# A change to a kernel

A Trainium2 kernel in raw Bass. Each change is traced through the code before it is run; then its result is given, and at the end why.

## The inputs

From the reference program:

~~~python
kernel_name = 'mk_dlrm_tower_d1_rec_r8_0ae9fb'
~~~

The reference program's inputs, by name, type and shape:

~~~text
dense_ctx: float32 [1024, 16]
ids: int32 [1024, 39]
tbl_0: float32 [12500, 16]
tbl_1: float32 [12500, 16]
tbl_2: float32 [1000, 16]
tbl_3: float32 [1000, 16]
tbl_4: float32 [12500, 16]
tbl_5: float32 [1250, 16]
tbl_6: float32 [125000, 16]
tbl_7: float32 [1250, 16]
tbl_8: float32 [1250, 16]
tbl_9: float32 [12500, 16]
tbl_10: float32 [1250, 16]
tbl_11: float32 [125000, 16]
tbl_12: float32 [125000, 16]
tbl_13: float32 [1000, 16]
tbl_14: float32 [12500, 16]
tbl_15: float32 [1250, 16]
tbl_16: float32 [1000, 16]
tbl_17: float32 [12500, 16]
tbl_18: float32 [1000, 16]
tbl_19: float32 [1250, 16]
tbl_20: float32 [12500, 16]
tbl_21: float32 [125000, 16]
tbl_22: float32 [1000, 16]
tbl_23: float32 [1000, 16]
tbl_24: float32 [125000, 16]
tbl_25: float32 [1250, 16]
tbl_26: float32 [125000, 16]
tbl_27: float32 [125000, 16]
tbl_28: float32 [1000, 16]
tbl_29: float32 [12500, 16]
tbl_30: float32 [12500, 16]
tbl_31: float32 [12500, 16]
tbl_32: float32 [1000, 16]
tbl_33: float32 [125000, 16]
tbl_34: float32 [12500, 16]
tbl_35: float32 [1000, 16]
tbl_36: float32 [12500, 16]
tbl_37: float32 [12500, 16]
tbl_38: float32 [12500, 16]
W_top1: float32 [400, 512]
b_top1: float32 [512]
W_top2: float32 [512, 256]
b_top2: float32 [256]
W_top3: float32 [256, 1]
L0_rec_W0: float32 [128, 1521]
L0_rec_b0: float32 [128]
L0_rec_W1: float32 [128, 4992]
L0_rec_b1: float32 [128]
L0_rec_W2: float32 [128, 4992]
L0_rec_b2: float32 [128]
~~~

## The kernel

This version passes the check below. Parts that the changes do not touch are left out, as marked.

~~~python
import concourse.bass as bass
from concourse import mybir
from contextlib import ExitStack
FIELDS, D, H = 39, 16, 128
P = 128
TABLES = FIELDS
def build_tower(nc, dense_ctx, ids, tables, W_top1, b_top1, W_top2, b_top2, W_top3, W0, b0, W1, b1, W2, b2, out):
    f32, f32r, i32 = mybir.dt.float32, mybir.dt.float32r, mybir.dt.int32
    ALU = mybir.AluOpType
    ACT = mybir.ActivationFunctionType
    AX = mybir.AxisListType
    BATCH = ids.shape[0]
    CHUNKS = BATCH // P
    COLS = D * P
    HALF = COLS // 2
    SHIFTS = FIELDS // 2 + 1
    WRAPPED = FIELDS + SHIFTS - 1
    TURNED = max(WRAPPED, P // 2 + 1)
    PER_TILE = P // FIELDS
    PAIR_TILES = -(-SHIFTS // PER_TILE)
    SHIFTS_OF = [min(PER_TILE, SHIFTS - PER_TILE * t) for t in range(PAIR_TILES)]
    ROWS_OF = [n * FIELDS for n in SHIFTS_OF]
    FIRST_SLOTS = 4
    BANK = 512
    GROUP = BANK // H
    GROUPS = -(-FIELDS // GROUP)
    TILES = 2 * PAIR_TILES
    TILE = [(half, t) for half in range(2) for t in range(PAIR_TILES)]
    SLOT_BEFORE = [16 * sum(SHIFTS_OF[TILE[k][1]] for k in range(i % 2, i, 2)) for i in range(TILES + 2)]
    RING = 4
    U_HALVES = 2
    U_ROWS = P // U_HALVES
    SAMPLES_PER_G = U_ROWS // D
    G_GROUPS = U_ROWS // SAMPLES_PER_G
    GCOLS = FIELDS + 1
    G_COLS = SAMPLES_PER_G * GCOLS
    G_AT_ONCE = 2
    G_ROUNDS = G_GROUPS // G_AT_ONCE
    MATMULS_PER_ROUND = G_AT_ONCE * U_HALVES
    M1, M2 = W_top1.shape[1], W_top2.shape[1]
    DENSE = dense_ctx.shape[1]
    DENSE_AT = 64
    ACT_GROUPS = [(0, 2, 4, 5, 7, 9) for d in range(D)]
    WIDTH = [min(GROUP, FIELDS - GROUP * g) for g in range(GROUPS)]
    ACT_BEFORE = [[sum(WIDTH[h] for h in range(g) if h in ACT_GROUPS[d]) for g in range(GROUPS + 1)]
                  for d in range(D)]
    DVE_BEFORE = [[sum(WIDTH[:g]) - ACT_BEFORE[d][g] for g in range(GROUPS + 1)] for d in range(D)]
    TERMS = [ACT_BEFORE[d][GROUPS] + 2 for d in range(D)]
    SUM_AFTER = {1: (0,), 3: (1,), 6: (2, 3)}
    SUM_PARTS = 4
    SUM_WIDTH = H // SUM_PARTS
    def scaled(c, d, g):
        if d < 0:
            c, d = c - 1, d + D
        return (sum(len(a) for a in ACT_GROUPS) * c + sum(len(a) for a in ACT_GROUPS[:d])
                + sum(h <= g for h in ACT_GROUPS[d]))
    def summed(c, d, fields):
        if d < 0:
            c, d = c - 1, d + D
        return sum(v[GROUPS] for v in DVE_BEFORE) * c + sum(v[GROUPS] for v in DVE_BEFORE[:d]) + fields
    TWO_AT = (6, 9)
    Z2_SLICES, Z2_FROM, Z2_AT_ONCE = (0, 1, 2), 4, 2
    DENSE_SLICE = 2
    H1_SLICE, H1_AT = 3, (6, 7, 8, 9)
    H2_SLICE = 4
    Y_SLICE, Y_AT = 5, 7
    COPY_SLICE, CUR_FROM, MOVE_SLICE = 2, 4, 5
    X0T_SLICES = (6, 7)
    G_FIRST = 8
    def tile_made(c, d, layer1, following):
        if d < PAIR_TILES - 1:
            return (c, PAIR_TILES + 1 + d) if layer1 else None
        if d < D // 2:
            return None
        return (c + 1, d - D // 2) if following else None
    def tile_multiplied(c, d, layer1, following):
        if d < PAIR_TILES:
            return (c, PAIR_TILES + d) if layer1 else None
        if d <= D // 2:
            return None
        return (c + 1, d - D // 2 - 1) if following else None
# ... lines 82 to 85 left out
    MID, MOVE_MID, HI_MID = 3, 2, 5
    MADE_MID, LO_MID = 1, 7
    GATHERS = (3, 3, 3, 3, 3, 0, 6, 5, 1, 1, 2, 2, 1, 2, 1, 3)
    INDEX_SLICE = 6
    LATE = sum(GATHERS[:INDEX_SLICE])
    assert sum(GATHERS) == FIELDS
    X2_WRITES = {13: 0, 2: 1, 6: 2}
    X2_LAST_AFTER, X0_AFTER = 9, 11
    X2_SLOTS = 8
    QUARTERS = 4
    ctx = ExitStack()
    with ctx:
        def sb(name, shape, dt=f32):
            return ctx.enter_context(nc.sbuf_tensor(name, shape, dt))
        def sem(name):
            return ctx.enter_context(nc.semaphore(name))
# ... lines 102 to 129 left out
        dense_t = x0_wide[dense_rows, M1:M1 + P]
# ... lines 131 to 140 left out
        g_t = sb("g_t", [P, GCOLS, P])
        z0_part = sb("z0_part", [P, P])
        z0 = sb("z0", [P, 2, P])
        dense_raw = sb("dense_raw", [P, DENSE])
        y_sb = sb("y_sb", [P, CHUNKS])
        z2_sb = g_t[:, 0, :]
# ... lines 147 to 152 left out
        ring = ctx.enter_context(nc.psum_tensor("ring", [P, RING, BANK], f32))
        l0_ps = ctx.enter_context(nc.psum_tensor("l0_ps", [P, HALF], f32))
        side = ctx.enter_context(nc.psum_tensor("side", [P, 2, BANK], f32))
        def pair_slot(chunk, i):
            if isinstance(chunk, int) and chunk == 0 and i < PAIR_TILES:
                s = i % FIRST_SLOTS
                count = sum(16 * SHIFTS_OF[k] for k in range(s, i + 1, FIRST_SLOTS))
                return pairs[:, s, :] if s < 2 else more_pairs[:, s - 2, :], pair_in[s], count
            s = i % 2
            return (pairs[:, s, :], pair_in[s],
                    loads(chunk, s) + SLOT_BEFORE[i] + 16 * SHIFTS_OF[TILE[i][1]])
        def loads(chunk, s):
            elsewhere = sum(16 * SHIFTS_OF[i] for i in range(PAIR_TILES) if i % 2 == s and i % FIRST_SLOTS >= 2)
            return SLOT_BEFORE[TILES + s] * chunk - elsewhere
        y_dram = out.rearrange("(c p) o -> p (c o)", p=P)
        x2_dram = nc.dram_tensor("x2_scratch", [U_HALVES, D, SAMPLES_PER_G, G_GROUPS, H], f32, kind="Internal").ap()
        x0_dram = nc.dram_tensor("x0_scratch", [P, D, FIELDS], f32, kind="Internal").ap()
        w0_in, w1_in, w2_in, ids_in, dense_in, small_in, top_in = (
            sem(n) for n in ("w0_in", "w1_in", "w2_in", "ids_in", "dense_in", "small_in", "top_in"))
# ... lines 172 to 177 left out
        x0t_ps, x0t_ready = sem("x0t_ps"), sem("x0t_ready")
# ... lines 179 to 181 left out
        x1_hi_ready, x1_lo_ready, z0_summed, z0_ready = (
            sem("x1_hi_ready"), sem("x1_lo_ready"), sem("z0_summed"), sem("z0_ready"))
# ... lines 184 to 187 left out
        dense_ps, dense_ready = sem("dense_ps"), sem("dense_ready")
        x0_out, blocks_in, g_ps, g_ready = sem("x0_out"), sem("blocks_in"), sem("g_ps"), sem("g_ready")
        z2_ps, z2_ready, h1_ps, h1_ready, h2_ps, h2_ready, y_ps, y_ready, y_out = (
            sem(n) for n in ("z2_ps", "z2_ready", "h1_ps", "h1_ready", "h2_ps", "h2_ready", "y_ps", "y_ready",
                             "y_out"))
        block = ctx.enter_context(nc.Block())
        def twos(ap):
            return ap.rearrange("p (a b) -> p a b", b=2)
        def term(d, t):
            return terms[:, d % 2, :, t, :]
        def scale_of(j, d):
            return e_mid[:, j, d:d + 1] if d < CUR_FROM else e_cur[:, d, j:j + 1]
        def after(eng, semaphore, count):
            if not isinstance(count, int) or count > 0:
                eng.wait_ge(semaphore, count)
        def steps(eng, step, unrolled=False):
            step(-1, 1, layer1=False, following=True, previous=False, mlp=False, gathers=True)
            step(0, 0, layer1=True, following=True, previous=False, mlp=False, gathers=True)
            step(1, 1, layer1=True, following=True, previous=True, mlp=False, gathers=True)
            if unrolled:
                for c in range(2, CHUNKS - 2):
                    step(c, c % 2, layer1=True, following=True, previous=True, mlp=True, gathers=True)
            else:
                with eng.Fori(2, CHUNKS - 3, 2) as c:
                    step(c, 0, layer1=True, following=True, previous=True, mlp=True, gathers=True)
                    step(c + 1, 1, layer1=True, following=True, previous=True, mlp=True, gathers=True)
            step(CHUNKS - 2, 0, layer1=True, following=True, previous=True, mlp=True, gathers=False)
            step(CHUNKS - 1, 1, layer1=True, following=False, previous=True, mlp=True, gathers=False)
            step(CHUNKS, 0, layer1=False, following=False, previous=True, mlp=True, gathers=False)
            step(CHUNKS + 1, 1, layer1=False, following=False, previous=False, mlp=True, gathers=False)
        def halves(c, layer1, following):
            return [(1, c)] * layer1 + [(0, c + 1)] * following
        SETUP_W1, SETUP_W2 = GROUPS, GROUPS
        SETUP_V = -(-PAIR_TILES // 4)
        SETUP = SETUP_V + SETUP_W1 + SETUP_W2
        @block.sync
        def _(sp):
# ... lines 225 to 237 left out
                sp.dma_start(btop2[:, :], b_top2.rearrange("(t p) -> p t", p=P)).then_inc(top_in, 16)
            sp.wait_ge(setup_ps, SETUP - SETUP_W2)
            sp.dma_start(w12_raw, W2).then_inc(w2_in, 16)
            def step(c, odd, layer1, following, previous, mlp, gathers):
                def pair_tile(chunk, i):
                    half, t = TILE[i]
                    products, loaded, _ = pair_slot(chunk, i)
                    if isinstance(chunk, int) and chunk == 0 and i < PAIR_TILES:
                        after(sp, pair_lo, i - FIRST_SLOTS + 1)
                        after(sp, v_made, 1)
                    else:
                        after(sp, pair_lo, TILES * chunk + i - 1)
                    for n in range(SHIFTS_OF[t]):
                        s = PER_TILE * t + n
                        sp.dma_start(products[n * FIELDS:(n + 1) * FIELDS, :],
                                     x0_t[s:s + FIELDS, half * HALF:(half + 1) * HALF]).then_inc(loaded, 16)
                def rep(chunk, half):
                    after(sp, x0t_ready, 4 * chunk + 2 * half + 2)
                    after(sp, pair_made, PAIR_TILES * (2 * chunk + half))
                    for n in range(PER_TILE):
                        sp.dma_start(x0_rep[n * FIELDS:(n + 1) * FIELDS, :],
                                     x0_t[0:FIELDS, half * HALF:(half + 1) * HALF]).then_inc(rep_in, 16)
                def x2_write(chunk, q):
                    n = D // QUARTERS
                    after(sp, x2_done, D * chunk + n * (q + 1))
                    after(sp, x2_in, 16 * chunk)
                    x = n * q % X2_SLOTS
                    for u in range(U_HALVES):
                        sp.dma_start(x2_dram[u, n * q:n * (q + 1), :, :, :].rearrange("d v g h -> (v g) d h"),
                                     x2_s[U_ROWS * u:U_ROWS * (u + 1), x:x + n, :]).then_inc(x2_out[q % 2], 16)
                def x2_back():
                    x2_write(c - 1, QUARTERS - 1)
                    for i in range(2):
                        after(sp, x2_out[i], 64 * c)
                    after(sp, g_ps, U_HALVES * G_GROUPS * (c - 1))
                    sp.dma_start(x2_r[:, :, :],
                                 x2_dram.rearrange("u d v g h -> (u d v) g h")).then_inc(x2_in, 16)
                def x0_write():
                    after(sp, e_cur_ready, c + 1)
                    after(sp, blocks_in, 16 * U_HALVES * SAMPLES_PER_G * c)
                    sp.dma_start(x0_dram, e_cur).then_inc(x0_out, 16)
                def blocks_back():
                    after(sp, x0_out, 16 * c)
                    after(sp, g_ps, U_HALVES * G_GROUPS * (c - 1))
                    for u in range(U_HALVES):
                        for v in range(SAMPLES_PER_G):
                            b = U_ROWS * u + G_GROUPS * v
                            sp.dma_start(
                                blocks[U_ROWS * u + v:U_ROWS * (u + 1):SAMPLES_PER_G, :, v, 0:FIELDS],
                                x0_dram[b:b + G_GROUPS, :, :].rearrange("g d f -> d g f")).then_inc(blocks_in, 16)
                if mlp:
                    after(sp, dense_ps, c - 2)
                    sp.dma_start(dense_raw[:, :], dense_ctx[bass.ds((c - 2) * P, P), :]).then_inc(dense_in, 16)
                if previous and not layer1:
                    blocks_back()
                    x2_back()
                if layer1:
                    for i in range(PAIR_TILES + 1, TILES):
                        pair_tile(c, i)
                        if previous and i == X2_LAST_AFTER:
                            x2_back()
                            blocks_back()
                        if i == X0_AFTER:
                            x0_write()
                        if following and i in X2_WRITES:
                            x2_write(c, X2_WRITES[i])
                if following:
# ... lines 305 to 309 left out
                        pair_tile(c + 1, i)
                        if layer1 and i in X2_WRITES:
                            x2_write(c, X2_WRITES[i])
                    rep(c + 1, 1)
                    pair_tile(c + 1, PAIR_TILES)
                if layer1 and not following:
                    for q in range(QUARTERS - 1):
                        x2_write(c, q)
            steps(sp, step, unrolled=True)
            for c0, c1 in ((0, CHUNKS - 1), (CHUNKS - 1, CHUNKS)):
                sp.wait_ge(y_ready, c1)
                with nc.allow_non_contiguous_dma(reason="a thousand words off the partitions"):
                    sp.dma_start(y_dram[:, c0:c1], y_sb[:, c0:c1]).then_inc(y_out, 16)
            sp.wait_ge(y_out, 32)
            for i in range(2):
# ... lines 325 to 327 left out
        def _(pool):
            def gather(chunk, f):
                nc.gpsimd.indirect_dma_start(
                    e_in[:, f, :], None, tables[f], bass.IndirectOffsetOnAxis(ap=idx[:, f:f + 1], axis=0)
                ).then_inc(gathered, 16)
# ... lines 333 to 339 left out
            pool.wait_ge(idx_ready, 1)
            for f in range(FIELDS):
                gather(0, f)
            def step(c, odd, layer1, following, previous, mlp, gathers):
                def next_index():
                    pool.wait_ge(gathered, 16 * FIELDS * (c + 2))
                    nc.gpsimd.tensor_copy(idx[:, :], ids_sb[:, c + 2, :]).then_inc(idx_ready, 1)
                    pool.wait_ge(idx_ready, c + 3)
                    pool.wait_ge(e_mid_ready, c + 2)
                def multiply_pairs(chunk, i):
                    half, t = TILE[i]
                    n = TILES * chunk + i
                    rows = ROWS_OF[t]
                    products, loaded, count = pair_slot(chunk, i)
                    if isinstance(chunk, int) and chunk == 0 and i == PAIR_TILES + 1:
                        pool.wait_ge(pair_made, n)
                    after(pool, rep_in, 16 * PER_TILE * (2 * chunk + half + 1))
                    after(pool, loaded, count)
                    nc.gpsimd.tensor_tensor(products[0:rows, :], x0_rep[0:rows, :], products[0:rows, :],
                                            ALU.mult).then_inc(pair_made, 1)
                def lower_pairs(chunk, i):
                    n = TILES * chunk + i
                    rows = ROWS_OF[TILE[i][1]]
                    if isinstance(chunk, int) and chunk == 0 and i == PAIR_TILES + 1:
                        pool.wait_ge(pair_lo, n)
                    after(pool, pair_hi, n + 1)
                    after(pool, pair_used, n - 1)
                    nc.gpsimd.tensor_tensor(pairs_lo[0:rows, i % 2, :], pair_slot(chunk, i)[0][0:rows, :],
                                            pairs_hi[0:rows, i % 2, :].bitcast(f32),
                                            ALU.subtract).then_inc(pair_lo, 1)
                for d in range(D):
                    made = tile_made(c, d, layer1, following) if layer1 else None
                    if made:
                        multiply_pairs(*made)
                    if layer1 and following and d < INDEX_SLICE:
                        for f in range(FIELDS - LATE + sum(GATHERS[:d]), FIELDS - LATE + sum(GATHERS[:d + 1])):
                            gather(c + 1, f)
                    if gathers and d == INDEX_SLICE - 1:
                        next_index()
                    if gathers and d >= INDEX_SLICE:
                        for f in range(sum(GATHERS[INDEX_SLICE:d]), sum(GATHERS[INDEX_SLICE:d + 1])):
                            gather(c + 2, f)
                    if made:
                        lower_pairs(*made)
            steps(pool, step)
        @block.scalar
        def _(act):
            def setup_copy(batch, dst, rows, width):
                act.wait_ge(setup_ps, batch + 1)
                nc.scalar.activation(dst, ring[0:rows, batch % RING, 0:width], ACT.Copy).then_inc(setup_hi, 1)
# ... lines 390 to 400 left out
                    n = min(BANK, FIELDS * H - BANK * q)
                    setup_copy(batch, dst[:, BANK * q:BANK * q + n], P, n)
                    batch += 1
            def step(c, odd, layer1, following, previous, mlp, gathers):
                def x1_half(chunk, half):
                    after(act, pair_used, PAIR_TILES * (2 * chunk + half + 1))
                    after(act, y_group, GROUPS * (D * (chunk - 1) + D // 2 * (half + 1)))
                    nc.scalar.activation(x1_hi[:, half * HALF:(half + 1) * HALF], l0_ps[:, :], ACT.Identity,
                                         bias=b0_col[:, 0:1]).then_inc(x1_hi_ready, 1)
                def move_x0(d):
                    if following and d == MOVE_SLICE:
                        after(act, gathered, 16 * FIELDS * (c + 2))
                        after(act, x0t_ps, 4 * (c + 1))
                        after(act, e_cur_ready, c + 1)
                        if layer1:
                            act.wait_ge(dve_unit, summed(c, CUR_FROM, 0))
                        nc.scalar.activation(e_mid[:, 0:FIELDS, :], e_in[:, :, :], ACT.Copy)
                        nc.scalar.activation(e_mid[:, FIELDS:WRAPPED, :], e_in[:, 0:WRAPPED - FIELDS, :],
                                             ACT.Copy).then_inc(e_mid_ready, 1)
                    if layer1 and d == COPY_SLICE:
                        after(act, dve_unit, summed(c, 0, 0))
                        after(act, x0_out, 16 * c)
                        nc.scalar.activation(e_cur, e_mid[:, 0:FIELDS, :].rearrange("p f d -> p d f"),
                                             ACT.Copy).then_inc(e_cur_ready, 1)
                def pair_upper(d):
                    made = tile_made(c, d, layer1, following)
                    if made:
                        chunk, i = made
                        n = TILES * chunk + i
                        rows = ROWS_OF[TILE[i][1]]
                        after(act, pair_made, n + 1)
                        after(act, pair_used, n - 1)
                        nc.scalar.activation(pairs_hi[0:rows, i % 2, :], pair_slot(chunk, i)[0][0:rows, :],
                                             ACT.Copy).then_inc(pair_hi, 1)
                def evacuate_g(chunk, r):
                    after(act, g_ps, MATMULS_PER_ROUND * (G_ROUNDS * chunk + r + 1))
                    after(act, y_ps, chunk)
                    for u in range(U_HALVES):
                        to = g_t[:, :, U_ROWS * u:U_ROWS * (u + 1)].rearrange("p j (v g) -> p j v g", g=G_GROUPS)
                        nc.scalar.activation(
                            to[:, :, :, G_AT_ONCE * r:G_AT_ONCE * (r + 1)],
                            side[:, u, 0:G_AT_ONCE * G_COLS].rearrange("p (g v j) -> p j v g", j=GCOLS,
                                                                       v=SAMPLES_PER_G),
                            ACT.Copy).then_inc(g_ready, 1)
                def side_work(d):
                    e = d - 1
                    if following and e in X0T_SLICES:
                        for q in range(2 * X0T_SLICES.index(e), 2 * X0T_SLICES.index(e) + 2):
                            after(act, x0t_ps, 4 * (c + 1) + q + 1)
                            for s in range(2):
                                if layer1:
                                    after(act, pair_in[s], loads(c + 1, s))
                            after(act, rep_in, 16 * PER_TILE * 2 * (c + 1))
                            nc.scalar.activation(x0_t[:, q * BANK:(q + 1) * BANK], side[0:WRAPPED, q % 2, :],
                                                 ACT.Copy).then_inc(x0t_ready, 1)
                    if mlp and e < 0:
                        evacuate_g(c - 2, G_ROUNDS - 1)
                    if previous and G_FIRST <= e:
                        evacuate_g(c - 1, e - G_FIRST)
                    if mlp and e == Z2_SLICES[-1]:
                        after(act, z2_ps, c - 1)
                        nc.scalar.activation(z2_sb, side[:, 0, 0:P], ACT.Identity,
                                             bias=b2_sum[:, 0:1]).then_inc(z2_ready, 1)
                    if mlp and e == DENSE_SLICE:
                        after(act, dense_ps, c - 1)
                        nc.scalar.activation(dense_t, side[0:DENSE, 1, 0:P], ACT.Copy).then_inc(dense_ready, 1)
                    if mlp and e == H1_SLICE:
                        after(act, h1_ps, c - 1)
                        for m in range(M1 // P):
                            last = nc.scalar.activation(h1_sb[:, m, :], side[:, 1, m * P:(m + 1) * P], ACT.Relu,
                                                        bias=btop1[:, m:m + 1])
                        last.then_inc(h1_ready, 1)
                    if mlp and e == H2_SLICE:
                        after(act, h2_ps, c - 1)
                        for m in range(M2 // P):
                            last = nc.scalar.activation(h2_sb[:, m, :], side[:, 0, m * P:(m + 1) * P], ACT.Relu,
                                                        bias=btop2[:, m:m + 1])
                        last.then_inc(h2_ready, 1)
                    if mlp and e == Y_SLICE:
                        after(act, y_ps, c - 1)
                        nc.scalar.activation(y_sb[:, bass.ds(c - 2, 1)], side[:, 1, 0:1], ACT.Copy).then_inc(y_ready, 1)
                for d in range(D):
                    if not layer1:
                        move_x0(d)
                        side_work(d)
                        if following and d == X0T_SLICES[0] + 1:
                            act.wait_ge(x0t_ready, 2)
                            for n in range(PER_TILE):
                                act.dma_start(x0_rep[n * FIELDS:(n + 1) * FIELDS, :],
# ... lines 490 to 526 left out
        def _(dve):
# ... lines 528 to 564 left out
                nc.vector.tensor_tensor(w1_lo[:, BANK * q:BANK * q + n], ring[:, batch % RING, 0:n],
                                        w1_hi[:, BANK * q:BANK * q + n].bitcast(f32),
                                        ALU.subtract).then_inc(setup_lo, 1)
            def step(c, odd, layer1, following, previous, mlp, gathers):
                def x1_lower(chunk, half):
                    x = slice(half * HALF, (half + 1) * HALF)
                    after(dve, x1_hi_ready, 2 * chunk + half + 1)
                    nc.vector.scalar_tensor_tensor(out=x1_lo[:, x], in0=l0_ps[:, :], scalar=b0_col[:, 0:1],
                                                   in1=x1_hi[:, x].bitcast(f32), op0=ALU.add,
                                                   op1=ALU.subtract).then_inc(x1_lo_ready, 1)
                def z0_half(chunk, half, slot):
                    if half == 1:
                        after(dve, h1_ps, chunk - 1)
                    dst = z0_part[:, :] if half == 0 else z0[:, slot, :]
                    nc.vector.tensor_reduce(dst, l0_ps[:, :].rearrange("p (d b) -> p b d", b=P),
                                            AX.X, ALU.add).then_inc(z0_summed, 1)
                    if half == 1:
                        after(dve, z0_summed, 2 * chunk + 2)
                        nc.vector.scalar_tensor_tensor(out=dst, in0=z0_part[:, :], scalar=b0_sum[:, 0:1],
                                                       in1=dst, op0=ALU.add, op1=ALU.add).then_inc(z0_ready, 1)
# ... lines 585 to 620 left out
                def side_work(d, g):
                    for half, chunk in halves(c, layer1, following):
                        if (d, g) == X1_LO_AT[half]:
                            x1_lower(chunk, half)
                        if (d, g) == Z0_AT[half]:
                            z0_half(chunk, half, odd)
                    if not layer1:
                        first_pairs(d, g)
# ... lines 629 to 669 left out
        def _(pe):
            pe.wait_ge(consts_made, 1)
            batch = 0
            def bank_free(batch):
                after(pe, setup_hi, batch - RING + 1)
                after(pe, setup_lo, min(batch - RING + 1, SETUP_V + SETUP_W1))
# ... lines 676 to 691 left out
                                                   w12_raw[:, j * H:(j + 1) * H], ident[:, :])
                    last.then_inc(setup_ps, 1)
                    batch += 1
            def step(c, odd, layer1, following, previous, mlp, gathers):
                def layer0(chunk, i, x):
                    half, t = TILE[i]
                    rows = ROWS_OF[t]
                    n = 2 * chunk + half
                    if x == 0:
                        if t == 0:
                            after(pe, x1_hi_ready, n)
                            after(pe, x1_lo_ready, n)
                            after(pe, z0_summed, n)
                        after(pe, pair_lo, TILES * chunk + i + 1)
                    p_hi, p_lo = pairs_hi[0:rows, i % 2, x:x + BANK], pairs_lo[0:rows, i % 2, x:x + BANK]
                    acc = l0_ps[:, x:x + BANK]
                    nc.tensor.matmul(acc, v_hi[0:rows, t, :], p_hi, start=(t == 0), stop=False)
                    nc.tensor.matmul(acc, v_lo[0:rows, t, :], p_hi, start=False, stop=False)
                    last = nc.tensor.matmul(acc, v_hi[0:rows, t, :], p_lo, start=False, stop=(t == PAIR_TILES - 1))
                    if x:
                        last.then_inc(pair_used, 1)
                def side_work(d, g):
                    if mlp and d in Z2_SLICES:
                        j0 = Z2_AT_ONCE * (GROUPS * Z2_SLICES.index(d) + g - Z2_FROM)
                        if j0 == 0:
                            after(pe, g_ready, U_HALVES * G_ROUNDS * (c - 1))
                        for j in range(max(j0, 0), min(j0 + Z2_AT_ONCE, FIELDS)):
                            last = nc.tensor.matmul(side[:, 0, 0:P], w2_t[:, j * H:(j + 1) * H], g_t[:, j, :],
                                                    start=(j == 0), stop=(j == FIELDS - 1))
                            if j == FIELDS - 1:
                                last.then_inc(z2_ps, 1)
                    if mlp and d == DENSE_SLICE and g == GROUPS - 1:
                        after(pe, dense_in, 16 * (c - 1))
                        after(pe, g_ready, U_HALVES * G_ROUNDS * (c - 1))
                        nc.tensor.transpose(side[0:DENSE, 1, 0:P], dense_raw[:, :], ident[:, :]).then_inc(dense_ps, 1)
                    if mlp and d == H1_SLICE and g in H1_AT:
                        m = H1_AT.index(g)
                        if m == 0:
                            after(pe, z2_ready, c - 1)
                            after(pe, z0_ready, c - 1)
                            after(pe, dense_ready, c - 1)
                        for k, z in enumerate((z0[:, odd, :], g_t[:, FIELDS, :], z2_sb, dense_t)):
                            w = wdense if k == 3 else wtop1[:, k, :]
                            last = nc.tensor.matmul(side[:, 1, m * P:(m + 1) * P], w[:, m * P:(m + 1) * P], z,
                                                    start=(k == 0), stop=(k == 3))
                        if m == M1 // P - 1:
                            last.then_inc(h1_ps, 1)
                    if mlp and d == H2_SLICE and g in TWO_AT:
                        after(pe, h1_ready, c - 1)
                        m = TWO_AT.index(g)
                        for k in range(M1 // P):
                            last = nc.tensor.matmul(side[:, 0, m * P:(m + 1) * P],
                                                    wtop2[:, k, m * P:(m + 1) * P], h1_sb[:, k, :],
                                                    start=(k == 0), stop=(k == M1 // P - 1))
                        if m == M2 // P - 1:
                            last.then_inc(h2_ps, 1)
                    if mlp and d == Y_SLICE and g == Y_AT:
                        after(pe, h2_ready, c - 1)
                        for k in range(M2 // P):
                            last = nc.tensor.matmul(side[:, 1, 0:1], h2_sb[:, k, :], wtop3[:, k:k + 1],
                                                    start=(k == 0), stop=(k == M2 // P - 1))
                        last.then_inc(y_ps, 1)
                    if following and d in X0T_SLICES and g in TWO_AT:
                        q = 2 * X0T_SLICES.index(d) + TWO_AT.index(g)
                        if q == 0:
                            after(pe, h2_ready, c - 1)
                            after(pe, y_ready, c - 1)
                            after(pe, g_ready, U_HALVES * G_ROUNDS * (c - 1))
                            after(pe, e_mid_ready, c + 2)
                        after(pe, x0t_ready, 4 * (c + 1) + q - 1)
                        for i in range(4):
                            last = nc.tensor.transpose(side[0:TURNED, q % 2, i * P:(i + 1) * P],
                                                       e_both[:, 0:TURNED, 4 * q + i], ident[:, :])
                        last.then_inc(x0t_ps, 1)
                    if previous and G_FIRST <= d and g in TWO_AT:
                        r = d - G_FIRST
                        i = TWO_AT.index(g)
                        if r == 0 and i == 0:
                            if following:
                                after(pe, x0t_ready, 4 * (c + 2))
                            after(pe, h2_ready, c - 1)
                            after(pe, y_ready, c - 1)
                            after(pe, x2_in, 16 * c)
                            after(pe, blocks_in, 16 * U_HALVES * SAMPLES_PER_G * c)
                            pe.wait_ge(own_made, 3)
                        if r and i == 0:
                            after(pe, g_ready, U_HALVES * (G_ROUNDS * (c - 1) + r))
                        n = G_AT_ONCE * r + i
                        for u in range(U_HALVES):
                            p = slice(U_ROWS * u, U_ROWS * (u + 1))
                            nc.tensor.matmul(side[:, u, G_COLS * i:G_COLS * (i + 1)], x2_r[p, n, :],
                                             blocks[p, n, :, :].rearrange("p v j -> p (v j)"),
                                             start=True, stop=True).then_inc(g_ps, 1)
                    used = tile_multiplied(c, d, layer1, following)
                    if used and g in L0_AT[d]:
# ... lines 787 to 813 left out
_TABLES = [f"tbl_{f}" for f in range(TABLES)]
_INS = (["dense_ctx", "ids"] + _TABLES + ["W_top1", "b_top1", "W_top2", "b_top2", "W_top3"]
        + [f"L0_rec_{kind}{layer}" for layer in range(3) for kind in "Wb"])
def kernel(**inputs):
# ... lines 818 to 823 left out
    for name in _INS:
        a = _np.ascontiguousarray(inputs[name])
        arrays[f"in_{name}"] = a
        aps[name] = nc.dram_tensor(f"in_{name}", a.shape, _mybir.dt.from_np(a.dtype), kind="ExternalInput").ap()
    batch = arrays["in_ids"].shape[0]
    out = nc.dram_tensor("out_y", (batch, 1), _mybir.dt.float32, kind="ExternalOutput").ap()
# ... lines 830 to 834 left out
~~~

## The check

Each version is built for the chip and then run in the instruction-level simulator with its race detector on. The run must end, and the outputs must be finite and agree with the reference within bounds. A version can fail by a data race, a semaphore race, a deadlock, NaN or inf, wrong values, a read of memory that it has not written, or a refusal by the build. The simulator fills memory that was never written with NaN and refuses most reads of bytes that still belong to an earlier tile.

## Change 1, to the kernel above

~~~diff
--- before.py
+++ after.py
@@ -34,9 +34,8 @@
     G_GROUPS = U_ROWS // SAMPLES_PER_G
     GCOLS = FIELDS + 1
     G_COLS = SAMPLES_PER_G * GCOLS
-    G_AT_ONCE = 2
-    G_ROUNDS = G_GROUPS // G_AT_ONCE
-    MATMULS_PER_ROUND = G_AT_ONCE * U_HALVES
+    G_OF = [range(0, 3), range(3, 6), range(6, 9), range(9, 12), range(12, 14), range(14, 16)]
+    G_ROUNDS = len(G_OF)
     M1, M2 = W_top1.shape[1], W_top2.shape[1]
     DENSE = dense_ctx.shape[1]
     DENSE_AT = 64
@@ -58,15 +57,15 @@
         if d < 0:
             c, d = c - 1, d + D
         return sum(v[GROUPS] for v in DVE_BEFORE) * c + sum(v[GROUPS] for v in DVE_BEFORE[:d]) + fields
+    G_SLICES, G_AT = (2, 3, 4, 5, 8, 9), (5, 7, 9)
     TWO_AT = (6, 9)
-    Z2_SLICES, Z2_FROM, Z2_AT_ONCE = (0, 1, 2), 4, 2
-    DENSE_SLICE = 2
-    H1_SLICE, H1_AT = 3, (6, 7, 8, 9)
-    H2_SLICE = 4
-    Y_SLICE, Y_AT = 5, 7
+    Z2_SLICES, Z2_FROM, Z2_AT_ONCE = (10, 11), 4, 3
+    DENSE_SLICE = 11
+    H1_SLICE, H1_AT = 12, (6, 7, 8, 9)
+    H2_SLICE = 13
+    Y_SLICE, Y_AT = 14, 7
     COPY_SLICE, CUR_FROM, MOVE_SLICE = 2, 4, 5
     X0T_SLICES = (6, 7)
-    G_FIRST = 8
     def tile_made(c, d, layer1, following):
         if d < PAIR_TILES - 1:
             return (c, PAIR_TILES + 1 + d) if layer1 else None
@@ -90,7 +89,7 @@
     LATE = sum(GATHERS[:INDEX_SLICE])
     assert sum(GATHERS) == FIELDS
     X2_WRITES = {13: 0, 2: 1, 6: 2}
-    X2_LAST_AFTER, X0_AFTER = 9, 11
+    X2_LAST_AFTER, X0_AFTER, BLOCKS_AFTER = 9, 11, 4
     X2_SLOTS = 8
     QUARTERS = 4
     ctx = ExitStack()
@@ -201,20 +200,19 @@
             if not isinstance(count, int) or count > 0:
                 eng.wait_ge(semaphore, count)
         def steps(eng, step, unrolled=False):
-            step(-1, 1, layer1=False, following=True, previous=False, mlp=False, gathers=True)
-            step(0, 0, layer1=True, following=True, previous=False, mlp=False, gathers=True)
-            step(1, 1, layer1=True, following=True, previous=True, mlp=False, gathers=True)
+            step(-1, 1, layer1=False, following=True, previous=False, gathers=True)
+            step(0, 0, layer1=True, following=True, previous=False, gathers=True)
+            step(1, 1, layer1=True, following=True, previous=True, gathers=True)
             if unrolled:
                 for c in range(2, CHUNKS - 2):
-                    step(c, c % 2, layer1=True, following=True, previous=True, mlp=True, gathers=True)
+                    step(c, c % 2, layer1=True, following=True, previous=True, gathers=True)
             else:
                 with eng.Fori(2, CHUNKS - 3, 2) as c:
-                    step(c, 0, layer1=True, following=True, previous=True, mlp=True, gathers=True)
-                    step(c + 1, 1, layer1=True, following=True, previous=True, mlp=True, gathers=True)
-            step(CHUNKS - 2, 0, layer1=True, following=True, previous=True, mlp=True, gathers=False)
-            step(CHUNKS - 1, 1, layer1=True, following=False, previous=True, mlp=True, gathers=False)
-            step(CHUNKS, 0, layer1=False, following=False, previous=True, mlp=True, gathers=False)
-            step(CHUNKS + 1, 1, layer1=False, following=False, previous=False, mlp=True, gathers=False)
+                    step(c, 0, layer1=True, following=True, previous=True, gathers=True)
+                    step(c + 1, 1, layer1=True, following=True, previous=True, gathers=True)
+            step(CHUNKS - 2, 0, layer1=True, following=True, previous=True, gathers=False)
+            step(CHUNKS - 1, 1, layer1=True, following=False, previous=True, gathers=False)
+            step(CHUNKS, 0, layer1=False, following=False, previous=True, gathers=False)
         def halves(c, layer1, following):
             return [(1, c)] * layer1 + [(0, c + 1)] * following
         SETUP_W1, SETUP_W2 = GROUPS, GROUPS
@@ -238,7 +236,7 @@
                 sp.dma_start(btop2[:, :], b_top2.rearrange("(t p) -> p t", p=P)).then_inc(top_in, 16)
             sp.wait_ge(setup_ps, SETUP - SETUP_W2)
             sp.dma_start(w12_raw, W2).then_inc(w2_in, 16)
-            def step(c, odd, layer1, following, previous, mlp, gathers):
+            def step(c, odd, layer1, following, previous, gathers):
                 def pair_tile(chunk, i):
                     half, t = TILE[i]
                     products, loaded, _ = pair_slot(chunk, i)
@@ -277,26 +275,24 @@
                     after(sp, blocks_in, 16 * U_HALVES * SAMPLES_PER_G * c)
                     sp.dma_start(x0_dram, e_cur).then_inc(x0_out, 16)
                 def blocks_back():
-                    after(sp, x0_out, 16 * c)
-                    after(sp, g_ps, U_HALVES * G_GROUPS * (c - 1))
+                    after(sp, x0_out, 16 * (c + 1))
+                    after(sp, g_ps, U_HALVES * G_GROUPS * c)
                     for u in range(U_HALVES):
                         for v in range(SAMPLES_PER_G):
                             b = U_ROWS * u + G_GROUPS * v
                             sp.dma_start(
                                 blocks[U_ROWS * u + v:U_ROWS * (u + 1):SAMPLES_PER_G, :, v, 0:FIELDS],
                                 x0_dram[b:b + G_GROUPS, :, :].rearrange("g d f -> d g f")).then_inc(blocks_in, 16)
-                if mlp:
-                    after(sp, dense_ps, c - 2)
-                    sp.dma_start(dense_raw[:, :], dense_ctx[bass.ds((c - 2) * P, P), :]).then_inc(dense_in, 16)
+                if previous:
+                    after(sp, dense_ps, c - 1)
+                    sp.dma_start(dense_raw[:, :], dense_ctx[(c - 1) * P:c * P, :]).then_inc(dense_in, 16)
                 if previous and not layer1:
-                    blocks_back()
                     x2_back()
                 if layer1:
                     for i in range(PAIR_TILES + 1, TILES):
                         pair_tile(c, i)
                         if previous and i == X2_LAST_AFTER:
                             x2_back()
-                            blocks_back()
                         if i == X0_AFTER:
                             x0_write()
                         if following and i in X2_WRITES:
@@ -310,11 +306,15 @@
                         pair_tile(c + 1, i)
                         if layer1 and i in X2_WRITES:
                             x2_write(c, X2_WRITES[i])
+                        if layer1 and i == BLOCKS_AFTER:
+                            blocks_back()
                     rep(c + 1, 1)
                     pair_tile(c + 1, PAIR_TILES)
                 if layer1 and not following:
                     for q in range(QUARTERS - 1):
                         x2_write(c, q)
+                        if q == 1:
+                            blocks_back()
             steps(sp, step, unrolled=True)
             for c0, c1 in ((0, CHUNKS - 1), (CHUNKS - 1, CHUNKS)):
                 sp.wait_ge(y_ready, c1)
@@ -340,7 +340,7 @@
             pool.wait_ge(idx_ready, 1)
             for f in range(FIELDS):
                 gather(0, f)
-            def step(c, odd, layer1, following, previous, mlp, gathers):
+            def step(c, odd, layer1, following, previous, gathers):
                 def next_index():
                     pool.wait_ge(gathered, 16 * FIELDS * (c + 2))
                     nc.gpsimd.tensor_copy(idx[:, :], ids_sb[:, c + 2, :]).then_inc(idx_ready, 1)
@@ -401,7 +401,7 @@
                     n = min(BANK, FIELDS * H - BANK * q)
                     setup_copy(batch, dst[:, BANK * q:BANK * q + n], P, n)
                     batch += 1
-            def step(c, odd, layer1, following, previous, mlp, gathers):
+            def step(c, odd, layer1, following, previous, gathers):
                 def x1_half(chunk, half):
                     after(act, pair_used, PAIR_TILES * (2 * chunk + half + 1))
                     after(act, y_group, GROUPS * (D * (chunk - 1) + D // 2 * (half + 1)))
@@ -433,13 +433,14 @@
                         nc.scalar.activation(pairs_hi[0:rows, i % 2, :], pair_slot(chunk, i)[0][0:rows, :],
                                              ACT.Copy).then_inc(pair_hi, 1)
                 def evacuate_g(chunk, r):
-                    after(act, g_ps, MATMULS_PER_ROUND * (G_ROUNDS * chunk + r + 1))
+                    groups = slice(G_OF[r].start, G_OF[r].stop)
+                    after(act, g_ps, U_HALVES * (G_GROUPS * chunk + groups.stop))
                     after(act, y_ps, chunk)
                     for u in range(U_HALVES):
                         to = g_t[:, :, U_ROWS * u:U_ROWS * (u + 1)].rearrange("p j (v g) -> p j v g", g=G_GROUPS)
                         nc.scalar.activation(
-                            to[:, :, :, G_AT_ONCE * r:G_AT_ONCE * (r + 1)],
-                            side[:, u, 0:G_AT_ONCE * G_COLS].rearrange("p (g v j) -> p j v g", j=GCOLS,
+                            to[:, :, :, groups],
+                            side[:, u, 0:G_COLS * len(G_OF[r])].rearrange("p (g v j) -> p j v g", j=GCOLS,
                                                                        v=SAMPLES_PER_G),
                             ACT.Copy).then_inc(g_ready, 1)
                 def side_work(d):
@@ -453,32 +454,30 @@
                             after(act, rep_in, 16 * PER_TILE * 2 * (c + 1))
                             nc.scalar.activation(x0_t[:, q * BANK:(q + 1) * BANK], side[0:WRAPPED, q % 2, :],
                                                  ACT.Copy).then_inc(x0t_ready, 1)
-                    if mlp and e < 0:
-                        evacuate_g(c - 2, G_ROUNDS - 1)
-                    if previous and G_FIRST <= e:
-                        evacuate_g(c - 1, e - G_FIRST)
-                    if mlp and e == Z2_SLICES[-1]:
-                        after(act, z2_ps, c - 1)
+                    if previous and e in G_SLICES:
+                        evacuate_g(c - 1, G_SLICES.index(e))
+                    if previous and e == Z2_SLICES[-1]:
+                        after(act, z2_ps, c)
                         nc.scalar.activation(z2_sb, side[:, 0, 0:P], ACT.Identity,
                                              bias=b2_sum[:, 0:1]).then_inc(z2_ready, 1)
-                    if mlp and e == DENSE_SLICE:
-                        after(act, dense_ps, c - 1)
+                    if previous and e == DENSE_SLICE:
+                        after(act, dense_ps, c)
                         nc.scalar.activation(dense_t, side[0:DENSE, 1, 0:P], ACT.Copy).then_inc(dense_ready, 1)
-                    if mlp and e == H1_SLICE:
-                        after(act, h1_ps, c - 1)
+                    if previous and e == H1_SLICE:
+                        after(act, h1_ps, c)
                         for m in range(M1 // P):
                             last = nc.scalar.activation(h1_sb[:, m, :], side[:, 1, m * P:(m + 1) * P], ACT.Relu,
                                                         bias=btop1[:, m:m + 1])
                         last.then_inc(h1_ready, 1)
-                    if mlp and e == H2_SLICE:
-                        after(act, h2_ps, c - 1)
+                    if previous and e == H2_SLICE:
+                        after(act, h2_ps, c)
                         for m in range(M2 // P):
                             last = nc.scalar.activation(h2_sb[:, m, :], side[:, 0, m * P:(m + 1) * P], ACT.Relu,
                                                         bias=btop2[:, m:m + 1])
                         last.then_inc(h2_ready, 1)
-                    if mlp and e == Y_SLICE:
-                        after(act, y_ps, c - 1)
-                        nc.scalar.activation(y_sb[:, bass.ds(c - 2, 1)], side[:, 1, 0:1], ACT.Copy).then_inc(y_ready, 1)
+                    if previous and e == Y_SLICE:
+                        after(act, y_ps, c)
+                        nc.scalar.activation(y_sb[:, bass.ds(c - 1, 1)], side[:, 1, 0:1], ACT.Copy).then_inc(y_ready, 1)
                 for d in range(D):
                     if not layer1:
                         move_x0(d)
@@ -565,7 +564,7 @@
                 nc.vector.tensor_tensor(w1_lo[:, BANK * q:BANK * q + n], ring[:, batch % RING, 0:n],
                                         w1_hi[:, BANK * q:BANK * q + n].bitcast(f32),
                                         ALU.subtract).then_inc(setup_lo, 1)
-            def step(c, odd, layer1, following, previous, mlp, gathers):
+            def step(c, odd, layer1, following, previous, gathers):
                 def x1_lower(chunk, half):
                     x = slice(half * HALF, (half + 1) * HALF)
                     after(dve, x1_hi_ready, 2 * chunk + half + 1)
@@ -692,7 +691,7 @@
                                                    w12_raw[:, j * H:(j + 1) * H], ident[:, :])
                     last.then_inc(setup_ps, 1)
                     batch += 1
-            def step(c, odd, layer1, following, previous, mlp, gathers):
+            def step(c, odd, layer1, following, previous, gathers):
                 def layer0(chunk, i, x):
                     half, t = TILE[i]
                     rows = ROWS_OF[t]
@@ -711,33 +710,33 @@
                     if x:
                         last.then_inc(pair_used, 1)
                 def side_work(d, g):
-                    if mlp and d in Z2_SLICES:
+                    if previous and d in Z2_SLICES:
                         j0 = Z2_AT_ONCE * (GROUPS * Z2_SLICES.index(d) + g - Z2_FROM)
                         if j0 == 0:
-                            after(pe, g_ready, U_HALVES * G_ROUNDS * (c - 1))
+                            after(pe, g_ready, U_HALVES * G_ROUNDS * c)
                         for j in range(max(j0, 0), min(j0 + Z2_AT_ONCE, FIELDS)):
                             last = nc.tensor.matmul(side[:, 0, 0:P], w2_t[:, j * H:(j + 1) * H], g_t[:, j, :],
                                                     start=(j == 0), stop=(j == FIELDS - 1))
                             if j == FIELDS - 1:
                                 last.then_inc(z2_ps, 1)
-                    if mlp and d == DENSE_SLICE and g == GROUPS - 1:
-                        after(pe, dense_in, 16 * (c - 1))
-                        after(pe, g_ready, U_HALVES * G_ROUNDS * (c - 1))
+                    if previous and d == DENSE_SLICE and g == GROUPS - 1:
+                        after(pe, dense_in, 16 * c)
+                        after(pe, g_ready, U_HALVES * G_ROUNDS * c)
                         nc.tensor.transpose(side[0:DENSE, 1, 0:P], dense_raw[:, :], ident[:, :]).then_inc(dense_ps, 1)
-                    if mlp and d == H1_SLICE and g in H1_AT:
+                    if previous and d == H1_SLICE and g in H1_AT:
                         m = H1_AT.index(g)
                         if m == 0:
-                            after(pe, z2_ready, c - 1)
-                            after(pe, z0_ready, c - 1)
-                            after(pe, dense_ready, c - 1)
-                        for k, z in enumerate((z0[:, odd, :], g_t[:, FIELDS, :], z2_sb, dense_t)):
+                            after(pe, z2_ready, c)
+                            after(pe, z0_ready, c)
+                            after(pe, dense_ready, c)
+                        for k, z in enumerate((z0[:, 1 - odd, :], g_t[:, FIELDS, :], z2_sb, dense_t)):
                             w = wdense if k == 3 else wtop1[:, k, :]
                             last = nc.tensor.matmul(side[:, 1, m * P:(m + 1) * P], w[:, m * P:(m + 1) * P], z,
                                                     start=(k == 0), stop=(k == 3))
                         if m == M1 // P - 1:
                             last.then_inc(h1_ps, 1)
-                    if mlp and d == H2_SLICE and g in TWO_AT:
-                        after(pe, h1_ready, c - 1)
+                    if previous and d == H2_SLICE and g in TWO_AT:
+                        after(pe, h1_ready, c)
                         m = TWO_AT.index(g)
                         for k in range(M1 // P):
                             last = nc.tensor.matmul(side[:, 0, m * P:(m + 1) * P],
@@ -745,8 +744,8 @@
                                                     start=(k == 0), stop=(k == M1 // P - 1))
                         if m == M2 // P - 1:
                             last.then_inc(h2_ps, 1)
-                    if mlp and d == Y_SLICE and g == Y_AT:
-                        after(pe, h2_ready, c - 1)
+                    if previous and d == Y_SLICE and g == Y_AT:
+                        after(pe, h2_ready, c)
                         for k in range(M2 // P):
                             last = nc.tensor.matmul(side[:, 1, 0:1], h2_sb[:, k, :], wtop3[:, k:k + 1],
                                                     start=(k == 0), stop=(k == M2 // P - 1))
@@ -754,21 +753,19 @@
                     if following and d in X0T_SLICES and g in TWO_AT:
                         q = 2 * X0T_SLICES.index(d) + TWO_AT.index(g)
                         if q == 0:
-                            after(pe, h2_ready, c - 1)
-                            after(pe, y_ready, c - 1)
-                            after(pe, g_ready, U_HALVES * G_ROUNDS * (c - 1))
+                            if previous:
+                                done = sum(r < X0T_SLICES[0] for r in G_SLICES)
+                                after(pe, g_ready, U_HALVES * (G_ROUNDS * (c - 1) + done))
                             after(pe, e_mid_ready, c + 2)
                         after(pe, x0t_ready, 4 * (c + 1) + q - 1)
                         for i in range(4):
                             last = nc.tensor.transpose(side[0:TURNED, q % 2, i * P:(i + 1) * P],
                                                        e_both[:, 0:TURNED, 4 * q + i], ident[:, :])
                         last.then_inc(x0t_ps, 1)
-                    if previous and G_FIRST <= d and g in TWO_AT:
-                        r = d - G_FIRST
-                        i = TWO_AT.index(g)
+                    if previous and d in G_SLICES and g in G_AT[:len(G_OF[G_SLICES.index(d)])]:
+                        r, i = G_SLICES.index(d), G_AT.index(g)
                         if r == 0 and i == 0:
-                            if following:
-                                after(pe, x0t_ready, 4 * (c + 2))
+                            after(pe, x0t_ready, 4 * (c + 1) if layer1 else 0)
                             after(pe, h2_ready, c - 1)
                             after(pe, y_ready, c - 1)
                             after(pe, x2_in, 16 * c)
@@ -776,7 +773,9 @@
                             pe.wait_ge(own_made, 3)
                         if r and i == 0:
                             after(pe, g_ready, U_HALVES * (G_ROUNDS * (c - 1) + r))
-                        n = G_AT_ONCE * r + i
+                            if following and G_SLICES[r] > X0T_SLICES[-1] >= G_SLICES[r - 1]:
+                                after(pe, x0t_ready, 4 * (c + 2))
+                        n = G_OF[r][i]
                         for u in range(U_HALVES):
                             p = slice(U_ROWS * u, U_ROWS * (u + 1))
                             nc.tensor.matmul(side[:, u, G_COLS * i:G_COLS * (i + 1)], x2_r[p, n, :],
~~~

### Trace

1. Hunks in order.
 - G constants: `G_OF` gives six rounds of 3,3,3,3,2,2 groups; `G_ROUNDS` = 6.
 - Slices: G at 2,3,4,5,8,9; z2 at 10,11; dense 11; H1 12; H2 13; Y 14. `G_FIRST` goes.
 - `BLOCKS_AFTER` = 4.
 - `steps`: `mlp` goes, as does the step CHUNKS+1.
 - SP: `blocks_back` moves one step earlier; the dense load is for chunk c-1.
 - Act: `evacuate_g` takes variable groups; MLP evacuations count c.
 - PE: the MLP waits count c; z0 slot `1 - odd`; the x0t and G waits change. Memories: `side` (2 banks), `g_t`, `blocks`, `x0_dram`, `dense_raw`, `z0`.

2. Shapes. U_ROWS = 64, SAMPLES_PER_G = 4, G_GROUPS = 16, GCOLS = 40, so G_COLS = 160. Three groups need 480 fp32 columns, within the 512 of a bank. The ranges cover 0..15 once. `G_AT[:len(...)]` gives three positions, or two in rounds 4 and 5. In `evacuate_g`, `0:G_COLS * len(G_OF[r])` splits as g = 3 or 2, v = 4, j = 40, and `to[:, :, :, groups]` has the same shape. It is partition plus three free dims, as before, fp32 PSUM to SBUF on ScalarE, which is legal.

3. Do several G matmuls with `start=True` in one bank hurt each other? The Trainium skill, on PSUM, says that `first_mm` clears bits of the bank, not data. Each is a complete group (`stop=True`) on its own columns, so nothing is accumulated later. The u halves go to different banks. Closed.

4. z2 loop. GROUPS = 10. Slice 10: j0 = 3*(g-4), so g = 0..3 give empty ranges and g = 4..9 give j = 0..17. Slice 11: j0 = 18 at g = 0, up to 36 at g = 6, which reaches j = 38 and increments `z2_ps`. From g = 7 on the range is empty. All 39 fields are used once.

5. Counts of `g_ps` and `g_ready`. Each chunk gives 32 and 12. Step 1, round 0: Act waits `U_HALVES * (0 + 3)` = 6, what three groups give; round 5 waits 32. Step c, round 0: 32(c-1)+6. PE for round r waits 2*(6(c-1)+r), so the preceding evacuation has finished before a bank is overwritten. z2 waits 12c, all rounds of chunks 0..c-1. These close.

6. x0t transposes between rounds 3 and 4. At slice 6, `done` = 4 and PE waits 2*(6(c-1)+4), so round 3 has left both banks. Round 4 at slice 8 has 8 > 7 >= 5 and waits `x0t_ready` 4*(c+2), the count after chunk c+1's four evacuations. Without `previous`, steps -1 and 0: step 0, q = 0 waits 3 and q = 1 waits 4, so the older transposes in banks 0 and 1 are out. In later steps the removed `h2_ready` and `y_ready` waits are already met at slice 2 on the same PE stream.

7. Round 0 in step c: `x0t_ready` 4*(c+1) is the total of steps -1..c-1; `h2_ready` and `y_ready` c-1 are MLPs of chunks 0..c-2. Both banks are free. At step CHUNKS the wait is 0; step CHUNKS-1 had already waited 4*CHUNKS and wrote no further transpose. Closed.

8. Bank use inside the MLP. z2 in bank 0 is evacuated with `z2_ready`; the dense transpose in bank 1 (slice 11, g = 9) comes after `g_ready` 12c. H1 in bank 1 waits `z2_ready` c and `dense_ready` c. H2 in bank 0 waits `h1_ready`; Y in bank 1 waits `h2_ready`, which follows on Act the H1 evacuation whose `h1_ready` PE waited for. No two engines are unordered on a bank.

9. `g_t` reuse. `evacuate_g(c - 1, ...)` waits `y_ps` c-1: Y of chunk c-2 follows z2 and H1 of that chunk on PE. `z2_sb` is `g_t[:, 0, :]`, written after `z2_ps` c, that is after the last read of field 0. Closed. Where h1_sb, h2_sb and x2_r lie is left out, so aliases there cannot be checked.

10. z0. DVE writes slot `odd` for chunk c in step c; H1 in step c needs chunk c-1, slot 1 - odd. Step 1 reads slot 0, loop step c even reads 1, step CHUNKS (odd = 0) reads 1 for an odd chunk. DVE's overwrite waits `h1_ps` chunk-1, so chunk-2, the same slot, has been read. `z0_ready` c is chunk c-1's increment. Closed.

11. `blocks` and `x0_dram`. In step 0, `x0_write` gives `x0_out` 16, `blocks_back` waits 16 and `g_ps` 0, then gives 8 DMAs, 128. Step 1: PE waits 128 at slice 2; `x0_write` waits 128 before overwriting the scratch; `blocks_back` waits `x0_out` 32 and `g_ps` 32, which is the end of chunk 0's reads at slice 9. Last: step CHUNKS-1 has no following, and `if q == 1` issues it; step CHUNKS waits 128*CHUNKS. Each full total is waited before the next DMA on it, which is what the Trainium skill on DMA asks, because partial counts say nothing about which bytes have landed.

12. Could SP stall in `blocks_back` for ever? It comes after `pair_tile(c + 1, 4)`, whose pair is made at d = 12. It needs G at PE slice 9, where layer 0 uses tile 0 of chunk c+1, already loaded. Tiles 5 and 6 follow later. At the tail, x2 write q = 1 needs x2 slices up to 7 only. No cycle.

13. PE now blocks at slice 2, g = 5 for `x2_in` 16c. SP issues `x2_back` after `pair_tile(c, 9)`, which needs tile 7's lower half from the preceding step. It then needs `x2_done` 16c, the last slice of chunk c-1. `sum_terms` is left out; `terms` holds two slices (`d % 2`), so that sum should belong to slice 0 or 1, whose y groups PE has already issued. No printed cycle; the exact place of that sum stays unseen.

14. Does PE's wait for `g_ready` at g = 5, or at z2's g = 4, come before groups that Act needs ahead of `side_work(d)`? The calling lines in Act are left out. The passing code has the same g = 4 wait at slice 0 for a round evacuated in Act's `side_work(0)`, so that call needs no later group there, and g = 5 is looser. The next waits, H1 at slice 12 g = 6 and after, use evacuations at d = 12, 13, 14; Y's at d = 15 is within `range(D)`.

15. Dense: step c loads rows (c-1)*P with c an integer on SP (`unrolled=True`), after `dense_ps` c-1; PE waits 16c. `y_sb` column c-1 fills 0..CHUNKS-1, and `y_ready` reaches CHUNKS in step CHUNKS, as the final stores want. Closed.

16. Weighing. No printed line shows a fault. The riskiest access is the earlier `blocks` refill in step c over blocks that chunk c-1's G reads, closed by `after(sp, g_ps, U_HALVES * G_GROUPS * c)`; next is PE's earlier wait on `x2_in`. What remains is unseen aliasing and the left-out sum position. The forecast is a pass.

Verdict before the run: it passes the check (chance of passing: 80 in 100).

### Result

The version passed the check.

## Why change 1 passed

A near version deadlocked:

~~~text
DeadlockException: Deadlock detected!
simulate(): machine quiescent with 48 timeline(s) still parked — deadlock:
  core 0 I-11873: parked on SemWait { wait: SyncWait { sync_type: semaphore, id: 139, ant_name: Some("x2_out0"), wait_mode: sem_ge_imm, wait_value: Some(480), wait_reg: None }, receive_overhead_ns: 7 }
  core 0 I-17978: parked on SemWait { wait: SyncWait { sync_type: semaphore, id: 137, ant_name: Some("dve_unit"), wait_mode: sem_ge_imm, wait_value: Some(1944), wait_reg: None }, receive_overhead_ns: 29 }
~~~

From that version to this one:

~~~diff
--- before.py
+++ after.py
@@ -312,7 +312,8 @@
                     pair_tile(c + 1, PAIR_TILES)
                 if layer1 and not following:
-                    blocks_back()
                     for q in range(QUARTERS - 1):
                         x2_write(c, q)
+                        if q == 1:
+                            blocks_back()
             steps(sp, step, unrolled=True)
             for c0, c1 in ((0, CHUNKS - 1), (CHUNKS - 1, CHUNKS)):
~~~

The delicate place is the last step with `layer1`, where nothing follows. `blocks_back` there waits `g_ps` for `U_HALVES * G_GROUPS * c`, so all G of the previous chunk, and the last G round is at slice 9. SP is one in-order stream, so anything behind that wait waits too.

`x2_s` has `X2_SLOTS` = 8 slots for 16 slices. Slices 8 to 11 reuse the slots of quarter 0, and 12 to 15 those of quarter 1. `if q == 1:` issues both writes before SP blocks, and these need only slices 0 to 7. Mid-run the order is the same: quarter 0 at tile 13, quarter 1 at tile 2, `blocks_back` after tile 4.

The near version called `blocks_back()` before the loop. Each chunk adds 64 to `x2_out0`, so 480 = 64 * 7 + 32: quarter 0 of chunk 7, never issued. `dve_unit` counts 256 a chunk, and 1944 = 1792 + 9 * 16 + 8: slice 9, after DVE's second group. Likely DVE holds the first wait and the stream leading to G's last round the second. Those waiting lines are left out and the message names no engine. The rule, from the code: a wait must not stand ahead of work that its own completion needs.

On a chip. No chip run of this version is shown, and a pass in the simulator leaves that open.

The trace in hindsight. The forecast was right. Step 12 came nearest: it asked whether SP stalls in `blocks_back`, and at the tail noted that quarter 1 needs "slices up to 7 only". It did not say that the eight `x2_s` slots make quarter 0's write necessary before the wait (quarter 1's slots are reused only from slice 12, after the last G round), so it closed the tail with half a reason. Step 16 ranked the refill of `blocks` as riskiest and passed over this order. Steps 13 and 14 rested on left-out lines (the place of the last sum, Act's calls), and step 9 left aliases open. The pass settles these for the simulator's run only.

To carry over. When a wait is moved earlier on an in-order DMA issue stream, list what stands behind it on that stream and check whether the awaited work needs any of it, ring slots to be freed included. Check the tail step separately.
